# A change to a kernel

A Trainium2 kernel in raw Bass. Each change is traced through the code before it is run; then its result is given, and at the end why.

## The inputs

From the reference program:

~~~python
kernel_name = 'mk_audio_tower_d1_tok_aud1d1024_r4_de934d'
~~~

The reference program's inputs, by name, type and shape:

~~~text
x: float32 [2, 327680]
L0_tok_W: float32 [256, 80]
L0_tok_b: float32 [256]
L0_tok_ln_gamma: float32 [256]
L0_tok_ln_beta: float32 [256]
L0_attn_Wq: float32 [256, 256]
L0_attn_bq: float32 [256]
L0_attn_Wv: float32 [256, 256]
L0_attn_bv: float32 [256]
L0_attn_hyperplanes: float32 [17, 6]
L0_ffn_base_w: float32 [256, 256]
L0_ffn_base_b: float32 [256]
L0_ffn_lora_A: float32 [8, 256, 16]
L0_ffn_lora_B: float32 [8, 16, 256]
L0_ffn_router_w: float32 [8, 256]
L0_ffn_router_b: float32 [8]
~~~

## The kernel

This version passes the check below. Parts that the changes do not touch are left out, as marked.

~~~python
import concourse.bass as bass
from concourse import mybir
from contextlib import ExitStack
FP32, BF16, FP16, INT32 = mybir.dt.float32, mybir.dt.bfloat16, mybir.dt.float16, mybir.dt.int32
ALU = mybir.AluOpType
ACT = mybir.ActivationFunctionType
AX = mybir.AxisListType
BATCH, SEQ, FRAME, HID = 2, 4096, 80, 256
HEADS, DH, BITS = 16, 16, 6
BUCKETS = 1 << BITS
EXPERTS, RANK = 8, 16
TOKENS = BATCH * SEQ
P = 128
GROUP = 512
SUB = GROUP // P
GROUPS = TOKENS // GROUP
FB = HID // P
TT = SEQ // P
HALF = 2048
CHUNK = 1024
MULT = 1536
EXPD = HALF - MULT
BANK = 512
# ... lines 24 to 26 left out
LN_EPS = 1e-5
LORA_SCALE = 2.0
QS = 4.0
SCORE = 1.0 / (QS * QS * HID ** 0.5)
# ... lines 31 to 34 left out
C_SLOTS, P_SLOTS, N_SLOTS = 3, 4, 2
class Steps:
    def __init__(self, eng, sem, base):
        self.eng, self.sem, self.base, self.n = eng, sem, base, 0
    def mark(self, ins):
        ins.then_inc(self.sem, 1)
        self.n += 1
        return self.n
    def wait(self, n):
        self.eng.wait_ge(self.sem, self.base + n)
def audio_tower(nc, x_t, w_tok, gamma, beta, wq_t, bq, wv_t, bv, hyper, hyper_b, base_w_t, base_b, lora_a, lora_b,
                router_t, router_b, eye, powers, head_ones, bucket_of, expert_rows, out, force_general=False):
    q_parts = nc.dram_tensor("q_parts", (2, HID, TOKENS), FP16).ap()
    v_rows = nc.dram_tensor("v_rows", (TOKENS, HID), FP32).ap()
    code_rows = nc.dram_tensor("code_rows", (HEADS, TOKENS), BF16).ap()
    norm_rows = nc.dram_tensor("norm_rows", (HEADS, TOKENS), FP32).ap()
    nu_rows = nc.dram_tensor("nu_rows", (HEADS, BATCH, SEQ), FP16).ap()
    with ExitStack() as ctx:
        def sb(name, shape, dt):
            return ctx.enter_context(nc.sbuf_tensor(name, shape, dt))
        def sem(name):
            return ctx.enter_context(nc.semaphore(name))
# ... lines 57 to 59 left out
        wq_sb = sb("wq_sb", [P, FB, HID], FP32)
        wv_sb = sb("wv_sb", [P, FB, HID], FP32)
        base_sb = sb("base_sb", [P, FB, HID], FP32)
        lora_a_sb = sb("lora_a_sb", [P, FB, EXPERTS * RANK], FP32)
        lora_b_sb = sb("lora_b_sb", [P, HID], FP32)
        router_sb = sb("router_sb", [P, FB, EXPERTS], FP32)
        bq_sb = sb("bq_sb", [P, FB], FP32)
        rows_sb = sb("rows_sb", [1, 2 * HID + EXPERTS + P], FP32)
        bv_row = rows_sb[0:1, 0:HID]
        base_b_row = rows_sb[0:1, HID:2 * HID]
        router_b_row = rows_sb[0:1, 2 * HID:2 * HID + EXPERTS]
        ones_row = rows_sb[0:1, 2 * HID + EXPERTS:]
        eye_sb = sb("eye_sb", [P, P], FP32)
        plane_sb = sb("plane_sb", [P, FB, HEADS * BITS], FP32)
        plane_b = sb("plane_b", [HEADS * BITS, 1], FP32)
        powers_sb = sb("powers_sb", [HEADS * BITS, HEADS], FP16)
        ones_h = sb("ones_h", [P, FB, HEADS], FP32)
        bucket_col = sb("bucket_col", [P, 1], FP32)
        expert_sb = sb("expert_sb", [EXPERTS, P], FP32)
        wait_carrier = sb("wait_carrier", [1, 1], FP32)
        neg_half = sb("neg_half", [P, SUB], FP32)
        hidden = sb("hidden", [P, TOKENS // P, HID], FP32)
# ... lines 82 to 97 left out
        def scratch(at, n, shape=None):
            v = flat[:, at:at + n]
            return v.rearrange("p (a b) -> p a b", b=shape) if shape else v
        def narrow(at, n, rows, dt):
            return coeff[0:rows, :, :].rearrange("p a b -> p (a b)")[:, at:at + n].bitcast(dt)
        x_in = narrow(0, 2 * GROUP, FRAME + 1, FP32)
        y = scratch(0, 1024, HID)
        x1 = scratch(2048, 1024, HID)
        x1t = scratch(3072, 1024, GROUP)
        q32 = scratch(4096, 1024, GROUP)
        sq = scratch(5120, 1024, GROUP)
        v_sb = scratch(6144, 1024, HID)
        q16 = [scratch(7168, 512).bitcast(FP16).rearrange("p (a b) -> p a b", b=GROUP),
               scratch(7680, 512).bitcast(FP16).rearrange("p (a b) -> p a b", b=GROUP)]
        norm_sb = narrow(1024, 2 * GROUP, HEADS, FP32)
        bits = narrow(2048, GROUP, HEADS * BITS, FP16)
        code_sb = narrow(2560, GROUP, HEADS, BF16)
        stats = sb("stats", [P, SUB, 6], FP32)
# ... lines 116 to 122 stand in the diff
        logit = sb("logit", [P, SUB, EXPERTS], FP32)
        ranked = sb("ranked", [P, SUB, 8], FP32)
        e_w = sb("e_w", [P, SUB, EXPERTS], FP32)
        e_mask = sb("e_mask", [P, SUB, EXPERTS], FP32)
        e_sum = sb("e_sum", [P, SUB], FP32)
        e_inv = sb("e_inv", [P, SUB], FP32)
        w_t = narrow(3072, 2 * GROUP, EXPERTS, FP32)
        norms = flat[0:ALL_HEADS, 0:SEQ]
        mids = flat[0:ALL_HEADS, SEQ:2 * SEQ]
        nu16 = narrow(0, SEQ, ALL_HEADS, FP16)
        peak = sb("peak", [32, 32], FP32)
        peak_t = sb("peak_t", [32, 32], FP32)
        peak_all = sb("peak_all", [1, 1], FP32)
        flag = sb("flag", [1, 1], INT32)
        row_max4 = sb("row_max4", [P, 4], FP32)
        row_max = sb("row_max", [P, TT], FP32)
        nu_t = sb("nu_t", [TT, P], FP32)
        nu_t16 = sb("nu_t16", [TT, P], FP16)
        psum = ctx.enter_context(nc.psum_tensor("psum", [P, 8 * BANK], FP32))
        def banks(a, n, shape=None, rows=P):
            v = psum[0:rows, a * BANK:(a + n) * BANK]
            return v.rearrange("p (a b) -> p a b", b=shape) if shape else v
        hp, xtp, qp, vp = banks(0, 2, HID), banks(2, 2, GROUP), banks(4, 2, GROUP), banks(6, 2, HID)
        planes_p, norm_p = banks(0, 1, rows=HEADS * BITS), banks(1, 1, rows=HEADS)
        code_row_p, code_col_p = banks(2, 1, rows=HEADS), banks(3, 1)[:, 0:SUB * HEADS]
        x_slot = [banks(0, 2), banks(2, 2)]
        x_pair, x_single = banks(0, 2), [banks(2, 1), banks(3, 1)]
        x_far, x_near = banks(4, 1), banks(5, 1)
        acc = [banks(6, 1), banks(7, 1)]
        x2tp, logit_p, w_tp = banks(0, 2, GROUP), banks(2, 1)[:, 0:SUB * EXPERTS], banks(3, 1, rows=EXPERTS)
        axt_p, w_exp_p, out_p = banks(4, 1), banks(5, 1), banks(6, 2, HID)
        weights_in = sem("weights_in")
        planes_in = sem("planes_in")
        consts_set = sem("consts_set")
# ... lines 157 to 162 stand in the diff
        gained = sem("gained")
        affine_ready = sem("affine_ready")
        gelu_ready = sem("gelu_ready")
        x1_ready = sem("x1_ready")
        x1t_psum = sem("x1t_psum")
        x1t_ready = sem("x1t_ready")
        q_psum = sem("q_psum")
        v_psum = sem("v_psum")
        q32_ready = sem("q32_ready")
        sq_ready = sem("sq_ready")
        v_ready = sem("v_ready")
        q16_ready = sem("q16_ready")
        planes_psum = sem("planes_psum")
        norm_psum = sem("norm_psum")
        bits_ready = sem("bits_ready")
        codes_psum = sem("codes_psum")
        norm_ready = sem("norm_ready")
        codes_ready = sem("codes_ready")
        q_stored = sem("q_stored")
        v_stored = sem("v_stored")
        code_stored = sem("code_stored")
        norm_stored = sem("norm_stored")
# ... lines 185 to 217 left out
        f_x2 = sem("f_x2")
        f_x2t_psum = sem("f_x2t_psum")
        f_x2t = sem("f_x2t")
# ... lines 221 to 225 left out
        f_wt = sem("f_wt")
        f_wexp_psum = sem("f_wexp_psum")
        f_wexp = sem("f_wexp")
        f_wax = sem("f_wax")
        f_out_psum = sem("f_out_psum")
        f_out = sem("f_out")
        stored = sem("stored")
        WEIGHT_LOADS = 18
        HEAD_LOADS = 15
        PIECE = 512
        PIECES = SEQ // PIECE + 4
        block = ctx.enter_context(nc.Block())
        def lag(eng, s, value):
            if not (isinstance(value, int) and value <= 0):
                eng.wait_ge(s, value)
        def over_groups(eng, body):
# ... lines 242 to 247 stand in the diff
            for dst, src in (
                (wtok_sb[:, :], w_tok),
                (gamma_sb[:, :], gamma.rearrange("(a n) -> a n", a=1).broadcast_to((P, HID))),
                (beta_sb[:, :], beta.rearrange("(a n) -> a n", a=1).broadcast_to((P, HID))),
                (wq_sb[:, :, :], wq_t.rearrange("(c p) n -> p c n", p=P)),
                (wv_sb[:, :, :], wv_t.rearrange("(c p) n -> p c n", p=P)),
                (base_sb[:, :, :], base_w_t.rearrange("(c p) n -> p c n", p=P)),
                (lora_a_sb[:, :, :], lora_a.rearrange("(c p) n -> p c n", p=P)),
                (lora_b_sb[:, :], lora_b),
                (router_sb[:, :, :], router_t.rearrange("(c p) n -> p c n", p=P)),
                (bq_sb[:, :], bq),
                (bv_row, bv.rearrange("(a n) -> a n", a=1)),
                (base_b_row, base_b.rearrange("(a n) -> a n", a=1)),
                (router_b_row, router_b.rearrange("(a n) -> a n", a=1)),
                (eye_sb[:, :], eye),
                (powers_sb[:, :], powers),
                (ones_h[:, :, :], head_ones),
                (bucket_col[:, :], bucket_of),
                (expert_sb[:, :], expert_rows),
            ):
                sp.dma_start(dst, src).then_inc(weights_in, 16)
                n += 1
            assert n == WEIGHT_LOADS
            sp.wait_ge(consts_set, 1)
            for h in range(HEADS):
                f, r = divmod(h * DH, P)
# ... lines 274 to 294 stand in the diff
            sp.wait_ge(code_stored, 16 * GROUPS)
            for b in range(BATCH):
                sp.dma_start(norms[b * HEADS:(b + 1) * HEADS, :], norm_rows[:, b * SEQ:(b + 1) * SEQ]).then_inc(norms_in, 16)
            def operand_rows(k_dst, q_dst, h16, off, s):
                for i in range(4):
                    for dst, part in ((k_dst, i // 2), (q_dst, i % 2)):
                        sp.dma_start(dst[DH * i:DH * (i + 1), :],
                                     q_parts[part, bass.ds(h16, DH), bass.ds(off, SEQ)]).then_inc(s, 16)
            sp.wait_ge(flag_ready, 1)
            wide = sp.value_load(flag[0:1, 0:1], min_val=0, max_val=1)
            with sp.If(wide < 1):
                sp.wait_ge(nu_ready, 1)
                for b in range(BATCH):
                    sp.dma_start(nu_rows[:, b, :], nu16[b * HEADS:(b + 1) * HEADS, :]).then_inc(nu_stored, 16)
                sp.wait_ge(nu_stored, 16 * BATCH)
            with sp.Else():
                with sp.Fori(0, BATCH) as b:
                    with sp.Fori(0, HEADS) as local:
# ... lines 313 to 316 left out
                        sp.dma_start(nu_rows[bass.ds(local, 1), bass.ds(b, 1), :].rearrange("a b (i p) -> (a b i) p", p=P), nu_t16[:, :]).then_inc(nu_stored, 16)
                sp.wait_ge(nu_stored, 16 * ALL_HEADS)
            def load_head(b, local, odd, first=False):
# ... lines 320 to 324 left out
                for i in range(4):
                    sp.dma_start(q_near[odd][DH * i:DH * (i + 1), :, :],
                                 q_parts[i % 2, bass.ds(local * DH, DH), bass.ds(b * SEQ, SEQ)].rearrange("d (a s) -> d a s", a=2)[:, :, MULT:HALF]).then_inc(s, 16)
                sp.dma_start(codes[odd][:, :], code_rows[bass.ds(local, 1), bass.ds(b * SEQ, SEQ)].broadcast_to((P, SEQ))).then_inc(s, 16)
                sp.dma_start(v_op[odd][:, :, 0:DH],
                             v_rows[bass.ds(b * SEQ, SEQ), bass.ds(local * DH, DH)].rearrange("(i p) d -> p i d", p=P)).then_inc(s, 16)
                lag(sp, shift_rows, h * PIECES)
                sp.dma_start(nu_b[P // 2:P, :], nu_rows[bass.ds(local, 1), bass.ds(b, 1), :].rearrange("a b s -> (a b) s").broadcast_to((P // 2, SEQ))).then_inc(s, 16)
            load_head(0, 0, 0, first=True)
            load_head(0, 1, 1, first=True)
            with sp.Fori(1, HEADS // 2) as pair:
                for odd in range(2):
                    load_head(0, pair * 2 + odd, odd)
            with sp.Fori(0, HEADS // 2) as pair:
                for odd in range(2):
                    load_head(1, pair * 2 + odd, odd)
            def out_group(g):
                sp.wait_ge(f_out, g + 1)
                sp.dma_start(out[bass.ds(g * GROUP, GROUP), :].rearrange("(k p) c -> p k c", p=P), out_sb).then_inc(stored, 16)
            with sp.Fori(0, GROUPS) as g:
                out_group(g)
            sp.wait_ge(stored, 16 * GROUPS)
        @block.gpsimd
        def _(pool):
# ... lines 349 to 351 left out
            pool.memset(ones_row, 1.0).then_inc(consts_set, 1)
# ... lines 353 to 357 left out
            def group(g):
                inv_sqrt(g * 2 + 1)
                pool.wait_ge(y_ready, g + 1)
                pool.tensor_tensor(y, y, gamma_sb[:, :].unsqueeze(1).broadcast_to((P, SUB, HID)), ALU.mult).then_inc(gained, 1)
                pool.wait_ge(gained, g + 1)
                pool.tensor_tensor(y, y, beta_sb[:, :].unsqueeze(1).broadcast_to((P, SUB, HID)), ALU.add).then_inc(affine_ready, 1)
                inv_sqrt(g * 2 + 2)
            over_groups(pool, group)
            up = slice(P // 2, P)
            def piece(h, odd, i):
                if i < SEQ // PIECE:
                    to = q_op[odd][up, i * PIECE:(i + 1) * PIECE]
                    pool.tensor_tensor(to, to, nu_b[up, i * PIECE:(i + 1) * PIECE], ALU.mult).then_inc(shift_rows, 1)
# ... lines 371 to 381 left out
            with pool.Fori(0, BATCH) as b:
                with pool.Fori(0, HEADS // 2) as p:
                    pair = b * (HEADS // 2) + p
                    for n in range(STEPS):
                        pool.wait_ge(masked_exp, pair * (2 * STEPS) + (2 * n + 4))
                        to = work[:, n % P_SLOTS, MULT:HALF]
                        pool.tensor_tensor(to, to, near_p[:, n % N_SLOTS, :], ALU.add).then_inc(mixed, 1)
                        if 20 <= n < 20 + PIECES:
                            pool.wait_ge(mixed, pair * STEPS + (n + N_SLOTS + 1))
                            if n == 20:
                                pool.wait_ge(onehots, pair * 2 + 2)
                            piece(pair * 2 + 1, 1, n - 20)
                        if HEAD_STEPS + 20 <= n < HEAD_STEPS + 20 + PIECES:
                            with pool.If(pair < ALL_HEADS // 2 - 1):
                                pool.wait_ge(mixed, pair * STEPS + (n + N_SLOTS + 1))
                                if n == HEAD_STEPS + 20:
                                    pool.wait_ge(onehots, pair * 2 + 3)
                                piece(pair * 2 + 2, 0, n - HEAD_STEPS - 20)
            with pool.Fori(0, GROUPS) as g:
                inv_sqrt(g + 2 * GROUPS + 1)
# ... lines 402 to 410 stand in the diff
                for f in range(FB):
# ... lines 412 to 421 stand in the diff
                act.wait_ge(probs_used, rounds * TT + P_SLOTS + TT)
                act.wait_ge(acc_turned, rounds + 1)
                act.activation(att_sb[:, half, :], acc[half], ACT.Copy).then_inc(acc_copied, 1)
            with act.Fori(0, ALL_HEADS // 2) as pair:
                for n in range(STEPS):
                    act.wait_ge(probs_used, pair * STEPS + (n + 1))
                    act.wait_ge(mixed, pair * STEPS + (n + 1))
                    act.wait_ge(masked_ready, pair * STEPS + (n + 1))
                    act.activation(work[:, n % P_SLOTS, MULT:HALF], x_far, ACT.Exp, scale=FAR * SCORE).then_inc(masked_exp, 1)
                    act.activation(near_p[:, n % N_SLOTS, :], x_near, ACT.Exp, scale=NEAR * SCORE).then_inc(masked_exp, 1)
                    act.wait_ge(scaled, pair * (2 * STEPS) + (2 * n + 5))
                    act.activation(work[:, n % P_SLOTS, 0:MULT], work[:, n % P_SLOTS, 0:MULT], ACT.Exp, scale=SCORE).then_inc(probs_ready, 1)
# ... lines 434 to 459 stand in the diff
                    for f in range(FB):
                        mm = pe.transpose(xtp[:, f, k * P:(k + 1) * P], x1[:, k, f * P:(f + 1) * P], eye_sb[:, :])
                mm.then_inc(x1t_psum, 1)
                pe.wait_ge(x1t_ready, g + 1)
                lag(pe, q32_ready, g * FB)
                for f in range(FB):
                    for c in range(FB):
                        mm = pe.matmul(qp[:, f, :], wq_sb[:, c, f * P:(f + 1) * P], x1t[:, c, :], start=(c == 0), stop=(c == FB - 1))
                mm.then_inc(q_psum, 1)
                lag(pe, v_ready, g)
                for k in range(SUB):
                    for c in range(FB):
                        pe.matmul(vp[:, k, :], x1t[:, c, k * P:(k + 1) * P], wv_sb[:, c, :], start=(c == 0), stop=False)
# ... lines 473 to 479 stand in the diff
                pe.wait_ge(sq_ready, g + 1)
                for f in range(FB):
                    mm = pe.matmul(norm_p, ones_h[:, f, :], sq[:, f, :], start=(f == 0), stop=(f == FB - 1))
                mm.then_inc(norm_psum, 1)
                pe.wait_ge(bits_ready, g + 1)
                pe.matmul(code_row_p, powers_sb[:, :], bits[:, :], start=True, stop=True)
# ... lines 486 to 492 stand in the diff
                pe.wait_ge(gen_zero, 2)
                with pe.Fori(0, ALL_HEADS) as h:
                    with pe.Fori(0, TT) as i:
                        pe.wait_ge(gen_in, h * (8 * 16) + 8 * 16)
                        for c in range(4):
                            n = (h * TT + i) * 4 + c
                            pe.wait_ge(gen_maxed, n + 1)
                            for j in range(2):
                                mm = pe.matmul(x_slot[c % 2][:, j * BANK:(j + 1) * BANK], q_op[0][:, bass.ds(i * P, P)],
                                               k_op[0][:, c * CHUNK + j * BANK:c * CHUNK + (j + 1) * BANK], start=True, stop=True)
                            mm.then_inc(gen_scores, 1)
                    pe.wait_ge(gen_rows, h * TT + TT)
                    pe.transpose(psum[0:TT, 4 * BANK:4 * BANK + P], row_max[:, :], eye_sb[:, :]).then_inc(gen_turned, 1)
            def scores(pair, n):
                odd, half, t = n // HEAD_STEPS, n // TT % 2, n % TT
                keys = k_op[odd][:, t * P:(t + 1) * P]
                pe.wait_ge(scaled, pair * (2 * STEPS) + (2 * n + 2))
                for j in range(2):
                    q0 = half * HALF + j * BANK
                    mm = pe.matmul(x_pair[:, j * BANK:(j + 1) * BANK], keys, q_op[odd][:, q0:q0 + BANK], start=True, stop=True)
                mm.then_inc(pair_ready, 1)
# ... lines 514 to 521 left out
            def values(pair, n):
# ... lines 523 to 527 left out
                for j in range(4):
                    mm = pe.matmul(acc[half][32 * j:32 * (j + 1), :], v_op[odd][:, t, :], work[:, n % P_SLOTS, j * BANK:(j + 1) * BANK],
                                   start=(t == 0), stop=(t == TT - 1), tile_position=(0, 32 * j))
                mm.then_inc(probs_used, 1)
            def turn(rounds, half):
                pe.wait_ge(acc_copied, rounds + 1)
                for i in range(4):
                    mm = pe.transpose(acc[half][:, i * P:(i + 1) * P], att_sb[:, half, i * P:(i + 1) * P], eye_sb[:, :])
                mm.then_inc(acc_turned, 1)
# ... lines 537 to 540 left out
            with pe.Fori(0, ALL_HEADS // 2) as pair:
                for n in range(STEPS):
                    if n + 2 == HEAD_STEPS:
                        pe.wait_ge(shift_rows, pair * (2 * PIECES) + 2 * PIECES)
                    if n + 2 < STEPS:
                        scores(pair, n + 2)
                        values(pair, n)
                        masked_scores(pair, n + 2)
                    else:
                        if n + 2 == STEPS:
                            with pe.If(pair < ALL_HEADS // 2 - 1):
                                pe.wait_ge(shift_rows, pair * (2 * PIECES) + 3 * PIECES)
                                scores(pair + 1, 0)
                        values(pair, n)
                        with pe.If(pair < ALL_HEADS // 2 - 1):
                            if n + 1 == STEPS:
                                scores(pair + 1, 1)
                            masked_scores(pair + 1, n + 2 - STEPS)
# ... lines 559 to 565 stand in the diff
                        mm = pe.transpose(x2tp[:, f, k * P:(k + 1) * P], x2[:, k, f * P:(f + 1) * P], eye_sb[:, :])
# ... lines 567 to 594 stand in the diff
                apart(s)
                for k in range(SUB):
                    at = s.mark(dve.bn_stats(stats[:, k, :], src(k)))
                s.wait(at)
                apart(s)
                for k in range(SUB):
                    at = s.mark(dve.bn_aggr(mv[:, k, :], stats[:, k, :]))
                s.wait(at)
                dve.tensor_scalar(var_e[:, :], mv[:, :, 1], eps, None, ALU.add).then_inc(var_ready, 1)
            def normalise(s, dst, src, done):
                for k in range(SUB):
                    ins = dve.tensor_scalar(dst(k), src(k), mv[:, k, 0:1], rstd[:, k:k + 1], ALU.subtract, ALU.mult)
                    if k < SUB - 1:
                        s.mark(ins)
                ins.then_inc(done, 1)
            for i in range(2):
                dve.memset(v_op[i][:, :, :], 0.0).then_inc(vec, 1)
            dve.memset(peak[:, :], 0.0).then_inc(vec, 1)
            dve.wait_ge(vec, 3)
            for i in range(2):
                dve.memset(v_op[i][:, :, DH:DH + 1], 1.0).then_inc(vec, 1)
            dve.wait_ge(vec, 5)
# ... lines 617 to 636 stand in the diff
                lag(dve, norm_stored, g * 16)
# ... lines 638 to 648 stand in the diff
            dve.wait_ge(peak_ready, 1)
            s.wait(s.mark(dve.transpose(peak_t[:, :], peak[:, :])))
            s.wait(s.mark(dve.tensor_reduce(peak_all[:, :], peak_t[0:1, :], AX.X, ALU.max)))
            s.wait(s.mark(dve.tensor_scalar(peak_all[:, :], peak_all[:, :], -1.0 if force_general else SAFE, None, ALU.is_le)))
            dve.tensor_scalar(flag[:, :], peak_all[:, :], -1.0, 1.0, ALU.mult, ALU.add).then_inc(flag_ready, 1)
            dve.wait_ge(mids_ready, 1)
            s.wait(s.mark(dve.tensor_tensor(mids, mids, norms, ALU.add)))
            s.wait(s.mark(dve.tensor_scalar(mids, mids, 0.5 / NEAR, None, ALU.mult)))
            s.wait(s.mark(dve.tensor_single_scalar(mids.bitcast(INT32), mids.bitcast(INT32), KEEP_5_BITS, ALU.bitwise_and)))
            dve.tensor_copy(nu16, mids).then_inc(nu_ready, 1)
            dve.wait_ge(nu_ready, 1)
            VEC2 = VEC1 + s.n
            wide = dve.value_load(flag[0:1, 0:1], min_val=0, max_val=1)
            with dve.If(wide > 0):
                dve.memset(x_slot[0], 0.0).then_inc(gen_maxed, 1)
                dve.memset(x_slot[1], 0.0).then_inc(gen_maxed, 1)
# ... lines 665 to 667 left out
                with dve.Fori(0, ALL_HEADS) as h:
                    with dve.Fori(0, TT) as i:
# ... lines 670 to 674 left out
                        dve.tensor_reduce(row_max[:, bass.ds(i, 1)], row_max4[:, :], AX.X, ALU.max).then_inc(gen_rows, 1)
                        dve.wait_ge(gen_rows, h * TT + i + 1)
                    dve.wait_ge(gen_turned, h + 1)
                    g2 = Steps(dve, gen_vec, h * 2)
                    g2.wait(g2.mark(dve.tensor_scalar(nu_t[:, :], psum[0:TT, 4 * BANK:4 * BANK + P], 1.0625 / FAR, None, ALU.mult)))
                    g2.wait(g2.mark(dve.tensor_single_scalar(nu_t[:, :].bitcast(INT32), nu_t[:, :].bitcast(INT32), KEEP_5_BITS, ALU.bitwise_and)))
# ... lines 681 to 697 left out
            def onehot(nth, odd, b, local):
# ... lines 699 to 702 left out
                dve.tensor_scalar(q_near[odd][up, :, :], last, bucket_col[up, 0:1], -BIG, ALU.not_equal, ALU.mult).then_inc(key_hots, 1)
                dve.tensor_scalar(far_add[up, :, :], last, bucket_col[up, 0:1], -BIG, ALU.is_equal, ALU.mult).then_inc(key_hots, 1)
                dve.tensor_scalar(q_op[odd][up, :], codes[odd][up, :], bucket_col[up, 0:1], NEAR, ALU.is_equal, ALU.subtract).then_inc(onehots, 1)
                dve.tensor_copy(code_col[odd][:, :], code_cols[:, bass.ds(b * TT, TT), bass.ds(local, 1)].rearrange("p i a -> p (i a)")).then_inc(code_col_ready, 1)
# ... lines 707 to 712 left out
            def attended(rounds, half, b, local):
                turned = acc[half].rearrange("p (i j d) -> p j i d", j=4, d=32)
                inv = inv_den[:, :].rearrange("p (j i) -> p j i", j=4)
                dve.wait_ge(acc_turned, rounds + 3)
                dve.reciprocal(inv, turned[:, :, :, DH]).then_inc(att_steps, 1)
                dve.wait_ge(att_steps, rounds * 2 + 3)
                dve.tensor_tensor(att_tok[:, :, :].rearrange("p (j i) d -> p j i d", j=4), turned[:, :, :, 0:DH],
                                  inv.unsqueeze(3).broadcast_to((P, 4, 4, DH)), ALU.mult).then_inc(acc_free, 1)
                dve.wait_ge(acc_free, rounds + 3)
                rows = hidden[:, bass.ds(b * TT + half * 16, 16), bass.ds(local * DH, DH)]
                dve.tensor_tensor(rows, rows, att_tok[:, :, :], ALU.add).then_inc(att_steps, 1)
            onehot(0, 0, 0, 0)
            def scale(pair, n, tile, q0, width):
                dve.tensor_tensor(work[:, n % P_SLOTS, q0:q0 + width], tile, coeff[:, n % C_SLOTS, q0:q0 + width], ALU.mult).then_inc(scaled, 1)
# ... lines 727 to 743 left out
                        with dve.Else():
                            with dve.If(b > 0):
                                attended(pair * 4 - 1, 1, 0, HEADS - 1)
                    if n == 12:
                        onehot(pair, 1, b, p * 2 + 1)
                    if n == HEAD_STEPS + 12:
                        with dve.If(p < HEADS // 2 - 1):
                            onehot(pair + 1, 0, b, (p * 2 + 2) & (HEADS - 1))
                        with dve.Else():
                            with dve.If(b < 1):
                                onehot(pair + 1, 0, 1, 0)
                    if n % TT == 6 and n > TT:
                        r = n // TT - 1
                        attended(pair * 4 + r, r % 2, b, p * 2 + r // 2)
            with dve.Fori(0, BATCH) as b:
# ... lines 759 to 770 stand in the diff
                for k in range(SUB):
                    at = s.mark(dve.max(ranked[:, k, :], logit[:, k, :]))
                s.wait(at)
                dve.tensor_tensor(e_w[:, :, :], logit[:, :, :], ranked[:, :, 0:1].broadcast_to((P, SUB, EXPERTS)), ALU.subtract).then_inc(f_diff, 1)
                at = s.mark(dve.tensor_tensor(e_mask[:, :, :], logit[:, :, :], ranked[:, :, 1:2].broadcast_to((P, SUB, EXPERTS)), ALU.is_ge))
                dve.wait_ge(f_exp, g + 1)
                s.wait(at)
                s.wait(s.mark(dve.tensor_tensor(e_mask[:, :, :], e_w[:, :, :], e_mask[:, :, :], ALU.mult)))
# ... lines 779 to 791 stand in the diff
    from concourse import mybir as _mybir
    from concourse.bass_utils import run_bass_kernel_spmd as _run
    x = inputs["x"]
    lay = _np.ascontiguousarray
    head_ones = _np.zeros((P, FB, HEADS), _np.float32)
    for h in range(HEADS):
        f, r = divmod(h * DH, P)
        head_ones[r:r + DH, f, h] = 1.0
    powers = _np.kron(_np.eye(HEADS), 2.0 ** _np.arange(BITS)[:, None]).astype(_np.float16)
    arrays = {
        "x_t": lay(_np.reshape(x, (TOKENS, FRAME)).T),
        "w_tok": lay(_np.concatenate([_np.asarray(inputs["L0_tok_W"]).T, _np.asarray(inputs["L0_tok_b"])[None]])),
        "gamma": inputs["L0_tok_ln_gamma"],
        "beta": inputs["L0_tok_ln_beta"],
        "wq_t": lay(_np.asarray(inputs["L0_attn_Wq"]).T),
        "bq": _np.reshape(inputs["L0_attn_bq"], (FB, P)).T,
# ... lines 808 to 813 left out
        "lora_a": lay(_np.reshape(_np.transpose(inputs["L0_ffn_lora_A"], (1, 0, 2)), (HID, EXPERTS * RANK))),
        "lora_b": lay(_np.reshape(inputs["L0_ffn_lora_B"], (EXPERTS * RANK, HID))),
# ... lines 816 to 821 left out
        "expert_rows": _np.kron(_np.eye(EXPERTS), _np.ones((1, RANK))).astype(_np.float32),
# ... lines 823 to 830 left out
~~~

## The check

Each version is built for the chip and then run in the instruction-level simulator with its race detector on. The run must end, and the outputs must be finite and agree with the reference within bounds. A version can fail by a data race, a semaphore race, a deadlock, NaN or inf, wrong values, a read of memory that it has not written, or a refusal by the build. The simulator fills memory that was never written with NaN and refuses most reads of bytes that still belong to an earlier tile.

## Change 1, to the kernel above

~~~diff
--- before.py
+++ after.py
@@ -116,7 +116,7 @@
         mv = sb("mv", [P, SUB, 2], FP32)
         var_e = sb("var_e", [P, SUB], FP32)
         rstd = sb("rstd", [P, SUB], FP32)
-        x2, x2t = y, scratch(1024, 1024, GROUP)
+        x2, x2t = y, [scratch(1024, 1024, GROUP), scratch(4096, 1024, GROUP)]
         wax = scratch(2048, 512)
         w_exp = scratch(2560, 512)
         out_sb = scratch(3072, 1024, HID)
@@ -157,6 +157,8 @@
         x_loaded = sem("x_loaded")
         tok_ready = sem("tok_ready")
         vec = sem("vec")
+        vec_b = sem("vec_b")
+        route = sem("route")
         var_ready = sem("var_ready")
         rstd_ready = sem("rstd_ready")
         y_ready = sem("y_ready")
@@ -242,6 +244,20 @@
             body(0)
             with eng.Fori(1, GROUPS) as g:
                 body(g)
+        def two_stages(eng, ahead, both, behind):
+            ahead(0)
+            both(0)
+            with eng.Fori(1, GROUPS - 1) as g:
+                both(g)
+            behind(GROUPS - 1)
+        def after_groups(eng, body):
+            body(0, 0, 2)
+            body(1, 1, 2)
+            with eng.Fori(1, GROUPS // 2 - 1) as two:
+                body(two * 2, 0, 2)
+                body(two * 2 + 1, 1, 2)
+            body(GROUPS - 2, 0, 1)
+            body(GROUPS - 1, 1, 0)
         @block.sync
         def _(sp):
             n = 0
@@ -274,21 +290,26 @@
                 sp.dma_start(plane_sb[r:r + DH, f, h * BITS:(h + 1) * BITS], hyper[0:DH, :]).then_inc(planes_in, 16)
                 sp.dma_start(plane_b[h * BITS:(h + 1) * BITS, :], hyper_b).then_inc(planes_in, 16)
             sp.wait_ge(consts_set, 3)
-            def group(g):
+            def load_group(g):
                 lag(sp, tok_ready, g)
                 sp.dma_start(x_in[0:FRAME, :], x_t[:, bass.ds(g * GROUP, GROUP)]).then_inc(x_loaded, 16)
-                def leave(g):
-                    sp.wait_ge(v_ready, g + 1)
-                    sp.wait_ge(q16_ready, g + 1)
-                    sp.wait_ge(norm_ready, g + 1)
-                    sp.dma_start(v_rows[bass.ds(g * GROUP, GROUP), :].rearrange("(k p) c -> p k c", p=P), v_sb).then_inc(v_stored, 16)
-                    for part in range(2):
-                        sp.dma_start(q_parts[part, :, bass.ds(g * GROUP, GROUP)].rearrange("(f p) s -> p f s", p=P), q16[part]).then_inc(q_stored, 16)
-                    sp.dma_start(norm_rows[:, bass.ds(g * GROUP, GROUP)], norm_sb[:, :]).then_inc(norm_stored, 16)
-                    sp.wait_ge(codes_ready, g + 1)
-                    sp.dma_start(code_rows[:, bass.ds(g * GROUP, GROUP)], code_sb[:, :]).then_inc(code_stored, 16)
+            def leave(g):
+                sp.wait_ge(v_ready, g + 1)
+                sp.wait_ge(q16_ready, g + 1)
+                sp.wait_ge(norm_ready, g + 1)
+                sp.wait_ge(codes_ready, g + 1)
+                sp.dma_start(v_rows[bass.ds(g * GROUP, GROUP), :].rearrange("(k p) c -> p k c", p=P), v_sb).then_inc(v_stored, 16)
+                for part in range(2):
+                    sp.dma_start(q_parts[part, :, bass.ds(g * GROUP, GROUP)].rearrange("(f p) s -> p f s", p=P), q16[part]).then_inc(q_stored, 16)
+                sp.dma_start(norm_rows[:, bass.ds(g * GROUP, GROUP)], norm_sb[:, :]).then_inc(norm_stored, 16)
+                sp.dma_start(code_rows[:, bass.ds(g * GROUP, GROUP)], code_sb[:, :]).then_inc(code_stored, 16)
+            load_group(0)
+            load_group(1)
+            with sp.Fori(0, GROUPS - 2) as g:
+                load_group(g + 2)
                 leave(g)
-            over_groups(sp, group)
+            leave(GROUPS - 2)
+            leave(GROUPS - 1)
             sp.wait_ge(norm_stored, 16 * GROUPS)
             sp.wait_ge(v_stored, 16 * GROUPS)
             sp.wait_ge(q_stored, 32 * GROUPS)
@@ -402,9 +423,10 @@
         @block.scalar
         def _(act):
             act.wait_ge(weights_in, 16 * WEIGHT_LOADS)
-            def group(g):
+            def gelu(g):
                 act.wait_ge(affine_ready, g + 1)
                 act.activation(hidden[:, bass.ds(g * SUB, SUB), :], y, ACT.Gelu).then_inc(gelu_ready, 1)
+            def queries(g):
                 act.wait_ge(x1t_psum, g + 1)
                 act.activation(x1t, xtp, ACT.Copy).then_inc(x1t_ready, 1)
                 act.wait_ge(q_psum, g + 1)
@@ -412,10 +434,18 @@
                     act.activation(q32[:, f, :], qp[:, f, :], ACT.Identity, bias=bq_sb[:, f:f + 1]).then_inc(q32_ready, 1)
                 act.wait_ge(q32_ready, g * FB + FB)
                 act.activation(sq, q32, ACT.Square, scale=QS).then_inc(sq_ready, 1)
+            def group_values(g):
                 act.wait_ge(v_psum, g + 1)
                 lag(act, v_stored, g * 16)
                 act.activation(v_sb, vp, ACT.Copy).then_inc(v_ready, 1)
-            over_groups(act, group)
+            def both(g):
+                queries(g)
+                gelu(g + 1)
+                group_values(g)
+            def behind(g):
+                queries(g)
+                group_values(g)
+            two_stages(act, gelu, both, behind)
             act.wait_ge(peak_ready, 1)
             act.activation(mids, norms, ACT.Sqrt, scale=peak[:, 0:1]).then_inc(mids_ready, 1)
             def copy_acc(rounds, half):
@@ -434,26 +464,39 @@
                     if n % TT == 3 and n > TT:
                         copy_acc(pair * 4 + (n // TT - 1), (n // TT - 1) % 2)
                 copy_acc(pair * 4 + 3, 1)
-            with act.Fori(0, GROUPS) as g:
+            def turned(g, par):
                 act.wait_ge(f_x2t_psum, g + 1)
-                act.activation(x2t, x2tp, ACT.Copy).then_inc(f_x2t, 1)
+                act.activation(x2t[par], x2tp, ACT.Copy).then_inc(f_x2t, 1)
+            def route_exp(g):
                 act.wait_ge(f_diff, g + 1)
                 act.activation(e_w[:, :, :], e_w[:, :, :], ACT.Exp).then_inc(f_exp, 1)
+            def weights_turned(g):
                 act.wait_ge(f_wt_psum, g + 1)
                 act.activation(w_t[:, :], w_tp, ACT.Copy).then_inc(f_wt, 1)
+            def weights_wide(g):
                 act.wait_ge(f_wexp_psum, g + 1)
                 act.activation(w_exp, w_exp_p, ACT.Copy).then_inc(f_wexp, 1)
+            def after(g, par, more):
+                weights_turned(g)
+                if more:
+                    turned(g + 1, 1 - par)
+                    route_exp(g + 1)
+                weights_wide(g)
+            turned(0, 0)
+            route_exp(0)
+            after_groups(act, after)
         @block.tensor
         def _(pe):
             pe.wait_ge(weights_in, 16 * WEIGHT_LOADS)
             pe.wait_ge(consts_set, 4)
             pe.wait_ge(planes_in, 32 * HEADS)
-            def group(g):
+            def tokens(g):
                 pe.wait_ge(x_loaded, g * 16 + 16)
-                lag(pe, norm_ready, g)
+                lag(pe, norm_ready, g - 1)
                 for k in range(SUB):
                     mm = pe.matmul(hp[:, k, :], x_in[:, k * P:(k + 1) * P], wtok_sb[:, :], start=True, stop=True)
                 mm.then_inc(tok_ready, 1)
+            def project(g, ahead):
                 pe.wait_ge(x1_ready, g + 1)
                 lag(pe, codes_ready, g)
                 for k in range(SUB):
@@ -473,7 +516,7 @@
                     mm = pe.matmul(vp[:, k, :], ones_row, bv_row, start=False, stop=True)
                 mm.then_inc(v_psum, 1)
                 pe.wait_ge(q32_ready, g * FB + FB)
-                pe.wait_ge(y_ready, g + 1)
+                pe.wait_ge(y_ready, g + 1 + ahead)
                 for f in range(FB):
                     mm = pe.matmul(planes_p, plane_sb[:, f, :], q32[:, f, :], start=(f == 0), stop=(f == FB - 1))
                 mm.then_inc(planes_psum, 1)
@@ -486,7 +529,10 @@
                 for k in range(SUB):
                     mm = pe.matmul(code_col_p[:, k * HEADS:(k + 1) * HEADS], bits[:, k * P:(k + 1) * P], powers_sb[:, :], start=True, stop=True)
                 mm.then_inc(codes_psum, 1)
-            over_groups(pe, group)
+            def both(g):
+                tokens(g + 1)
+                project(g, 1)
+            two_stages(pe, tokens, both, lambda g: project(g, 0))
             pe.wait_ge(flag_ready, 1)
             wide = pe.value_load(flag[0:1, 0:1], min_val=0, max_val=1)
             with pe.If(wide > 0):
@@ -559,7 +605,7 @@
                     if n % TT == 4 and n > TT:
                         turn(pair * 4 + (n // TT - 1), (n // TT - 1) % 2)
                 turn(pair * 4 + 3, 1)
-            with pe.Fori(0, GROUPS) as g:
+            def route_scores(g, par):
                 pe.wait_ge(f_x2, g + 1)
                 for k in range(SUB):
                     for f in range(FB):
@@ -567,28 +613,37 @@
                 mm.then_inc(f_x2t_psum, 1)
                 pe.wait_ge(f_x2t, g + 1)
                 for k in range(SUB):
+                    to = logit_p[:, k * EXPERTS:(k + 1) * EXPERTS]
                     for c in range(FB):
-                        pe.matmul(logit_p[:, k * EXPERTS:(k + 1) * EXPERTS], x2t[:, c, k * P:(k + 1) * P], router_sb[:, c, :], start=(c == 0), stop=False)
-                    mm = pe.matmul(logit_p[:, k * EXPERTS:(k + 1) * EXPERTS], ones_row, router_b_row, start=False, stop=True)
+                        pe.matmul(to, x2t[par][:, c, k * P:(k + 1) * P], router_sb[:, c, :], start=(c == 0), stop=False)
+                    mm = pe.matmul(to, ones_row, router_b_row, start=False, stop=True)
                 mm.then_inc(f_logits, 1)
-                for c in range(FB):
-                    pe.matmul(axt_p, lora_a_sb[:, c, :], x2t[:, c, :], start=(c == 0), stop=(c == FB - 1))
+            def after(g, par, more):
                 pe.wait_ge(f_w, g + 1)
                 for k in range(SUB):
                     mm = pe.transpose(w_tp[:, k * P:(k + 1) * P], e_w[:, k, :], eye_sb[:, :])
                 mm.then_inc(f_wt_psum, 1)
+                if more:
+                    route_scores(g + 1, 1 - par)
+                for c in range(FB):
+                    pe.matmul(axt_p, lora_a_sb[:, c, :], x2t[par][:, c, :], start=(c == 0), stop=(c == FB - 1))
                 pe.wait_ge(f_wt, g + 1)
                 pe.matmul(w_exp_p, expert_sb[:, :], w_t[:, :], start=True, stop=True).then_inc(f_wexp_psum, 1)
-                pe.wait_ge(f_wax, g + 1)
+                lag(pe, f_out, g)
                 for k in range(SUB):
                     for c in range(FB):
-                        pe.matmul(out_p[:, k, :], x2t[:, c, k * P:(k + 1) * P], base_sb[:, c, :], start=(c == 0), stop=False)
+                        pe.matmul(out_p[:, k, :], x2t[par][:, c, k * P:(k + 1) * P], base_sb[:, c, :], start=(c == 0), stop=False)
                     pe.matmul(out_p[:, k, :], ones_row, base_b_row, start=False, stop=False)
+                    if k == 0:
+                        pe.wait_ge(f_wax, g + 1)
                     mm = pe.matmul(out_p[:, k, :], wax[:, k * P:(k + 1) * P], lora_b_sb[:, :], start=False, stop=True)
                 mm.then_inc(f_out_psum, 1)
+            route_scores(0, 0)
+            after_groups(pe, after)
         @block.vector
         def _(dve):
-            PRO, EPI = 28, 23
+            LN_STEPS = 2 + 2 * SUB + SUB - 1
+            ROUTE_STEPS = SUB + 6
             def apart(s):
                 s.mark(dve.memset(wait_carrier[:, :], 0.0))
             def norm_stats(s, src, eps):
@@ -617,20 +672,29 @@
             dve.wait_ge(planes_in, 32 * HEADS)
             dve.wait_ge(weights_in, 16 * WEIGHT_LOADS)
             VEC0 = 5
-            def group(g):
-                s = Steps(dve, vec, g * PRO + VEC0)
+            def hidden_rows(g):
+                return lambda k: hidden[:, bass.ds(g * SUB + k, 1), :].rearrange("p a c -> p (a c)")
+            def tokens(g):
+                s = Steps(dve, vec, g * (2 * LN_STEPS) + VEC0)
                 dve.wait_ge(tok_ready, g + 1)
                 norm_stats(s, lambda k: hp[:, k, :], LN_EPS)
                 dve.wait_ge(rstd_ready, g * 2 + 1)
                 normalise(s, lambda k: y[:, k, :], lambda k: hp[:, k, :], y_ready)
+                assert s.n == LN_STEPS
+            def attention_input(g):
+                s = Steps(dve, vec, g * (2 * LN_STEPS) + (VEC0 + LN_STEPS))
                 dve.wait_ge(gelu_ready, g + 1)
-                norm_stats(s, lambda k: hidden[:, bass.ds(g * SUB + k, 1), :].rearrange("p a c -> p (a c)"), LN_EPS)
+                norm_stats(s, hidden_rows(g), LN_EPS)
                 dve.wait_ge(rstd_ready, g * 2 + 2)
-                normalise(s, lambda k: x1[:, k, :], lambda k: hidden[:, bass.ds(g * SUB + k, 1), :].rearrange("p a c -> p (a c)"), x1_ready)
+                normalise(s, lambda k: x1[:, k, :], hidden_rows(g), x1_ready)
+                assert s.n == LN_STEPS
+            def split_queries(g):
                 dve.wait_ge(q32_ready, g * FB + FB)
                 lag(dve, q_stored, g * 32)
-                s.wait(s.mark(dve.tensor_scalar(q16[0], q32, QS, None, ALU.mult)))
+                dve.tensor_scalar(q16[0], q32, QS, None, ALU.mult).then_inc(vec_b, 1)
+                dve.wait_ge(vec_b, g * 2 + 1)
                 dve.scalar_tensor_tensor(q16[1], q32, QS, q16[0], ALU.mult, ALU.subtract).then_inc(q16_ready, 1)
+            def buckets(g):
                 dve.wait_ge(planes_psum, g + 1)
                 dve.tensor_scalar(bits[:, :], planes_p, plane_b[:, 0:1], 0.0, ALU.add, ALU.is_ge).then_inc(bits_ready, 1)
                 dve.wait_ge(norm_psum, g + 1)
@@ -638,11 +702,21 @@
                 dve.tensor_copy(norm_sb[:, :], norm_p).then_inc(norm_ready, 1)
                 dve.wait_ge(codes_psum, g + 1)
                 lag(dve, code_stored, g * 16)
-                s.mark(dve.tensor_copy(code_sb[:, :], code_row_p))
+                dve.tensor_copy(code_sb[:, :], code_row_p).then_inc(vec_b, 1)
                 dve.tensor_copy(code_cols[:, bass.ds(g * SUB, SUB), :], code_col_p.rearrange("p (k h) -> p k h", h=HEADS)).then_inc(codes_ready, 1)
-                assert s.n == PRO
-            over_groups(dve, group)
-            VEC1 = VEC0 + PRO * GROUPS
+            def ahead(g):
+                tokens(g)
+                attention_input(g)
+            def both(g):
+                tokens(g + 1)
+                split_queries(g)
+                attention_input(g + 1)
+                buckets(g)
+            def behind(g):
+                split_queries(g)
+                buckets(g)
+            two_stages(dve, ahead, both, behind)
+            VEC1 = VEC0 + 2 * LN_STEPS * GROUPS
             s = Steps(dve, vec, VEC1)
             dve.wait_ge(norms_in, 16 * BATCH)
             dve.tensor_reduce(peak[:, 0:1], norms, AX.X, ALU.max).then_inc(peak_ready, 1)
@@ -759,12 +833,14 @@
                 with dve.Fori(0, HEADS // 2) as p:
                     head_pair(b * (HEADS // 2) + p, b, p)
             attended(2 * ALL_HEADS - 1, 1, 1, HEADS - 1)
-            def after(g):
-                s = Steps(dve, vec, g * EPI + VEC2)
-                rows = lambda k: hidden[:, bass.ds(g * SUB + k, 1), :].rearrange("p a c -> p (a c)")
-                norm_stats(s, rows, LN_EPS)
+            def experts_input(g):
+                s = Steps(dve, vec, g * LN_STEPS + VEC2)
+                norm_stats(s, hidden_rows(g), LN_EPS)
                 dve.wait_ge(rstd_ready, g + 2 * GROUPS + 1)
-                normalise(s, lambda k: x2[:, k, :], rows, f_x2)
+                normalise(s, lambda k: x2[:, k, :], hidden_rows(g), f_x2)
+                assert s.n == LN_STEPS
+            def routing(g):
+                s = Steps(dve, route, g * ROUTE_STEPS)
                 dve.wait_ge(f_logits, g + 1)
                 s.wait(s.mark(dve.tensor_copy(logit[:, :, :], logit_p.rearrange("p (k e) -> p k e", e=EXPERTS))))
                 apart(s)
@@ -779,13 +855,21 @@
                 s.wait(s.mark(dve.tensor_reduce(e_sum[:, :], e_mask[:, :, :], AX.X, ALU.add)))
                 s.wait(s.mark(dve.reciprocal(e_inv[:, :], e_sum[:, :])))
                 dve.scalar_tensor_tensor(e_w[:, :, :], e_mask[:, :, :], LORA_SCALE, e_inv[:, :].unsqueeze(2).broadcast_to((P, SUB, EXPERTS)), ALU.mult, ALU.mult).then_inc(f_w, 1)
+                assert s.n == ROUTE_STEPS
+            def after(g, par, more):
+                if more:
+                    routing(g + 1)
                 dve.wait_ge(f_wexp, g + 1)
                 dve.tensor_tensor(wax, axt_p, w_exp, ALU.mult).then_inc(f_wax, 1)
+                if more == 2:
+                    experts_input(g + 2)
                 dve.wait_ge(f_out_psum, g + 1)
                 lag(dve, stored, g * 16)
                 dve.tensor_tensor(out_sb, out_p, hidden[:, bass.ds(g * SUB, SUB), :], ALU.add).then_inc(f_out, 1)
-                assert s.n == EPI
-            over_groups(dve, after)
+            experts_input(0)
+            routing(0)
+            experts_input(1)
+            after_groups(dve, after)
 def kernel(**inputs):
     import numpy as _np
     import concourse.bacc as _bacc
~~~

### Trace

1. The hunks, in order.
 - `x2t` becomes two slots, `scratch(1024,1024)` and `scratch(4096,1024)`.
 - Semaphores `vec_b` and `route` are new.
 - `two_stages` and `after_groups` are new loop shapes.
 - SP: `load_group` and `leave` are split, with loads two groups ahead (`x_in`, `x_loaded`, the store semaphores).
 - ACT prologue: `gelu`, `queries`, `group_values`; gelu runs one group ahead.
 - ACT epilogue: `turned`, `route_exp`, `weights_turned`, `weights_wide`.
 - PE prologue: `tokens` (banks 0-1, `hp`) is split from `project`, its lag is now `g - 1`, and the y wait becomes `g + 1 + ahead`.
 - PE epilogue: `route_scores(g + 1)` sits inside `after(g)`.
 - DVE: step counts, the prologue split in four, the epilogue split in three.

2. Step counts. `norm_stats` marks 1+4+1+4 = 10 and `normalise` marks 3, so 13; `LN_STEPS = 2 + 8 + 3` = 13. Old PRO 28 = 26 plus the two marks now on `vec_b`. Routing marks copy 1, apart 1, max 4, e_mask 1, mult 1, reduce 1, reciprocal 1 = 10 = `SUB + 6`. Old EPI 23 = 13 + 10. `VEC1 = 5 + 26*16` = 421 agrees. `vec_b` gains 2 per group, and the wait `g * 2 + 1` is the first of group g. All close.

3. SP. `load_group(0)` has no wait. `load_group(1)` has `lag(sp, tok_ready, 1)`, met when PE has finished the token matmuls of group 0. `load_group(g+2)` waits for `tok_ready >= g+2`. So `x_in` is never overwritten under its reader, and `x_loaded` reaches 32 only after group 0's matmuls. `leave(g)` waits for all four ready semaphores of g. Closed for `x_in`. It should be noted that `x_loaded >= 32` rests only on `tok_ready >= 1` and the DMA.

4. PE prologue, middle trip g = 5. `tokens(6)` waits `x_loaded >= 112` and `norm_ready >= 5`, so group 4's `norm_p` and `planes_p` have been read (DVE does bits before norm). The other tenant of banks 0-1 is `hp` of group 5, read by DVE `tokens(5)`. Earlier on PE, `project(4, 1)` waited `y_ready >= 4+1+1` = 6, which is DVE's last read of `hp` for group 5. Closed for the middle trip by `pe.wait_ge(y_ready, g + 1 + ahead)`.

5. PE prologue, first trip. Does anything hold `tokens(1)` until DVE has read `hp` of group 0? `two_stages` gives `ahead(0)` = `tokens(0)`, then `both(0)` = `tokens(1)`, `project(0, 1)`. No `project` comes between the two token calls.
 - `tokens(0)`: `x_loaded >= 16`, four matmuls into `hp`, `tok_ready` = 1.
 - `tokens(1)`: `pe.wait_ge(x_loaded, 32)`, then `lag(pe, norm_ready, g - 1)` with value 0. `lag` skips an integer `<= 0`, so no wait is issued.
 - It then writes `hp[:, k, :]`, the same banks 0 and 1, with `start=True`.

 The reader is DVE `tokens(0)`: `dve.wait_ge(tok_ready, 1)`, bn_stats over `hp`, bn_aggr, `var_ready`, the GPSIMD inverse root, `rstd_ready >= 1`, then `normalise(... hp[:, k, :] ..., y_ready)`. Its last `hp` read increments `y_ready` to 1.

6. Can another chain order these? By step 3, `x_loaded` = 32 follows from `tok_ready >= 1` and one load; SP waits on nothing from DVE between `load_group(0)` and `load_group(1)`. PE's first wait on `y_ready` is in `project(0, 1)`, after `tokens(1)`. `x1_ready` is also waited there. Thus DVE's reads of `hp` group 0 and PE's writes of `hp` group 1 both hang off `tok_ready >= 1` and have no edge between them. In the earlier code `project` of group 0 waited `y_ready >= 1` before the second token matmuls. The Trainium skill's PSUM page requires semaphore guarding by bank and quadrant, and says TensorE writing while VectorE reads one bank × quadrant raises a collision. This stays a finding: unordered read and write of banks 0-1.

7. Could it end in deadlock first? `tokens(1)` waits only for `x_loaded`; DVE `attention_input(0)` waits for gelu 0, which ACT issues first. PE `project(0,1)` waits `y_ready >= 2`, from DVE `tokens(1)`, which DVE runs before `split_queries(0)`. Pool meets `var_ready` in the order tokens(0), attention(0), tokens(1), as DVE issues them. No cycle.

8. Other prologue buffers. `y` for g+1 is written after DVE waited `gelu_ready >= g+1` in `attention_input(g)`. `x1` for g+1 is written after `split_queries(g)` waited `q32_ready`, which follows the transposes. ACT rewrites `x1t` after `group_values(g)` waited `v_psum`. `planes_p` over `hp` of g+1 is held by the `ahead` wait. Last trip: `both(14)` does `tokens(15)`, and `project(15, 0)` waits `y_ready >= 16`, reachable. Closed.

9. Epilogue. `x2t[0]` is columns 1024-2047 and `x2t[1]` 4096-5119; `wax`, `w_exp` and `out_sb` fill 2048-4095, so nothing overlaps. ACT's `turned(g+1)` needs `f_x2t_psum >= g+2`, issued after PE's group g-1 output matmuls that read the same slot. DVE `experts_input(g+2)` rewrites `x2` after `routing(g+1)` waited `f_logits >= g+2`. `e_w` is rewritten after the same wait, behind PE's transposes of group g. `out_p` is held by `lag(pe, f_out, g)`; `axt_p` and `w_exp_p` by the previous `f_wax` wait. Bodies run 0, 1, 2..13, 14, 15, with parity matching. No further fault.

10. Forecast. The sole fault found is at the very first groups and exists on every schedule as a missing edge: PE's second `hp` write against DVE's bn_stats and normalise reads of the first. The race detector should report it before any value is compared; wrong values would be the consequence on an unlucky schedule. A data race is expected.

Verdict before the run: it fails with a data race (chance of passing: 5 in 100).

### Result

The version failed with a data race.

~~~text
PsumBankConflict: PSUM bank conflict (core 0): PE WRITE(psum) and the earlier DVE READ(psum) both use PSUM bank 0, partitions 0-31, and nothing orders them: the earlier instruction is DVE instruction #8 and engine PE is only synchronized with DVE instructions through #0.
Prior Instruction I-5799 : DVE BNStats out=[dt.float32@stats_set+6:[[24, 128], [1, 6]]] in=[dt.float32@psum_set+256:[[4096, 128], [1, 256]]]  update:S[vec]++1
Current Instruction I-2979 :  PE Matmult wait:S[x_loaded]>=32 out=[dt.float32@psum_set:[[4096, 128], [1, 256]]] in=[dt.float32@wtok_sb_set:[[256, 81], [1, 256]], dt.float32@coeff_set:[[2304, 81], [1, 128]]] start_tensor_calc=True stop_tensor_calc=True tile_size=(128, 128) tile_position=(0, 0) 
~~~

## Trying a fix

Step 5 found this, and step 6 showed that no other chain orders it. PE I-2979, waiting `x_loaded` >= 32, is the first matmul of `tokens(1)`; DVE I-5799 reads group 0's `hp` in bank 0. PE needs `y_ready` >= 1 before it writes.

~~~diff
--- before.py
+++ after.py
@@ -494,4 +494,5 @@
                 pe.wait_ge(x_loaded, g * 16 + 16)
                 lag(pe, norm_ready, g - 1)
+                lag(pe, y_ready, g)
                 for k in range(SUB):
                     mm = pe.matmul(hp[:, k, :], x_in[:, k * P:(k + 1) * P], wtok_sb[:, :], start=True, stop=True)
~~~

`tokens(1)` now waits for `y_ready` >= 1, raised by the last `hp` read of group 0. DVE reaches it from `tok_ready` and the inverse root alone, so no cycle arises. `tokens(0)` skips the wait, and later groups already hold it through `project`. No count or space changes. The remaining risk is a hidden fault in the reordered prologue or epilogue, whose printed buffers recount as ordered; left-out lines keep some doubt. Chance of passing: 83 in 100.

The patched version passed the check.

The pass confirms that `y_ready` was the missing edge; the patched version was not run on a chip. The patch cures the fault. It gives up only the unsafe overlap of `tokens(1)` with group 0's `hp` reads, and from `tokens(2)` on the wait repeats what `project` holds. DVE also passes `dve.wait_ge(planes_in, 32 * HEADS)` and the `weights_in` wait before `tokens(0)`; PE waits for the same counts before it raises `tok_ready`, so they add no cycle.

## Why change 1 failed

The deciding rule, in the message and the Trainium skill's PSUM page, is that TensorE and VectorE accesses to one bank × quadrant must be ordered, even where their bytes differ. Before the change, `group(0)` held `pe.wait_ge(y_ready, g + 1)` ahead of the second token matmuls. That page measures error 1004 and wrong read data for overlapping accesses, so a chip would be exposed too (not run).

The trace in hindsight. Steps 5 and 6 decided the case and hold: the skipped `lag` at value 0, and a chain through `x_loaded` that never passes DVE's reads. Recounts agree: 13 steps per norm, 10 for routing, `VEC1` = 421, epilogue groups 2 to 13 in the loop. The patched version differs from the failing one by the added wait, so its run supports steps 7, 8 and 9 in the simulator: no cycle, the other prologue buffers and the epilogue buffers. It does not test step 4 alone, because the added wait also covers the later `hp` trips; that closure rests on the code, where `project(4, 1)` waits for `y_ready >= 6` before `tokens(6)`.

To carry over. When a loop is turned into a two-stage pipeline, check the prologue where the ahead stage runs twice before the behind stage. A wait that guarded a shared buffer or PSUM bank may sit in the behind stage, and a lag of `g - 1` is skipped at `g` = 1.
